# A change to a kernel

A Trainium2 kernel in Tile for eight cores. Each change is traced through the code before it is run; then its result is given, and at the end why.

## The inputs

From the reference program:

~~~python
kernel_name = 'mk_flamingo_gated_d1_seqx_r2_3557a7'
~~~

The reference program's inputs, by name, type and shape, before any split over the cores:

~~~text
x: bfloat16 [16, 512, 512]
ctx_1024: bfloat16 [16, 512, 512]
g_xattn: bfloat16 [1]
g_ffn: bfloat16 [1]
L0_xattn_Wq: bfloat16 [512, 1024]
L0_xattn_Wk: bfloat16 [512, 1024]
L0_xattn_Wv: bfloat16 [512, 1024]
L0_xattn_Wo: bfloat16 [1024, 512]
L0_ffn_W_r: bfloat16 [512, 512]
L0_ffn_W_k: bfloat16 [512, 512]
L0_ffn_W_v: bfloat16 [512, 512]
L0_ffn_mu_r: bfloat16 [512]
L0_ffn_mu_k: bfloat16 [512]
~~~

## The kernel

This version passes the check below.

~~~python
from concourse import mybir
import concourse.bass as bass
from concourse.libnrt import PhysicalAddress, get_dma_mask_from_physical, logical_to_physical_core_id
F32 = mybir.dt.float32
BF = mybir.dt.bfloat16
I32 = mybir.dt.int32
AF = mybir.ActivationFunctionType
ALU = mybir.AluOpType
B = 2
S = 512
D = 512
H = 16
NP = 8
VW = 66
EPS = 1e-5
CLAMP = 60.0
SUM_LO, SUM_HI = 1e-18, 1e25
def input_shard_spec():
    ax = ("core_a", "core_b", "hbm")
    return {"x": (ax, None, None), "ctx_1024": (ax, None, None)}
def kernel(tc, ins, outs):
    nc = tc.nc
    out = outs[0]
    x_d, c_d = ins["x"], ins["ctx_1024"]
    groups = [list(range(8))]
    with (
        tc.sbuf_pool(name="const", bufs=1) as cst,
        tc.sbuf_pool(name="work", bufs=2) as wk,
        tc.sbuf_pool(name="recv", bufs=1) as rp,
        tc.psum_pool(name="ps_s", bufs=2) as ps_s,
        tc.psum_pool(name="ps_m", bufs=2) as ps_m,
        tc.psum_pool(name="ps_o", bufs=1) as ps_o,
        tc.psum_pool(name="ps_t", bufs=1) as ps_t,
    ):
        x_sb = [cst.tile([128, 4, D], BF, name=f"x{b}") for b in range(B)]
        c_sb = [wk.tile([128, 4, D], BF, name="raw", bufs=3) for b in range(B)]
        wq = cst.tile([128, 4, 1024], BF, name="wq")
        wk_ = cst.tile([128, 4, 1024], BF, name="wk_")
        wv = cst.tile([128, 4, 1024], BF, name="wv")
        wo = cst.tile([128, 8, D], BF, name="wo")
        wfrT = cst.tile([128, 4, 4, 128], BF, name="wfrT")
        wfkT = cst.tile([128, 4, 4, 128], BF, name="wfkT")
        wfvT = cst.tile([128, 4, 4, 128], BF, name="wfvT")
        def load_act(dst, src, b, lo=0, hi=4):
            nc.sync.dma_start(out=dst[:, lo:hi, :],
                              in_=src[b].rearrange("(t p) d -> p t d", p=128)[:, lo:hi, :])
        def load_w(dst, name, lo=None, hi=None):
            src = ins[name].rearrange("(c p) n -> p c n", p=128)
            if lo is None:
                nc.sync.dma_start(out=dst[:], in_=src)
            else:
                nc.sync.dma_start(out=dst[:, :, lo:hi], in_=src[:, :, lo:hi])
        load_act(c_sb[0], c_d, 0, 0, 2)
        load_act(c_sb[0], c_d, 0, 2, 4)
        load_w(wk_, "L0_xattn_Wk", 0, 256)
        load_act(x_sb[0], x_d, 0)
        load_w(wk_, "L0_xattn_Wk", 256, 512)
        load_w(wq, "L0_xattn_Wq", 0, 512)
        load_w(wv, "L0_xattn_Wv", 0, 512)
        load_w(wk_, "L0_xattn_Wk", 512, 1024)
        load_w(wq, "L0_xattn_Wq", 512, 1024)
        load_w(wv, "L0_xattn_Wv", 512, 1024)
        mu = cst.tile([128, 2, 4], BF, name="mu")
        g_raw = cst.tile([128, 2], BF, name="g_raw")
        wfk = wk.tile([128, 4, D], BF, name="raw", bufs=3)
        load_w(wfk, "L0_ffn_W_k")
        load_act(c_sb[1], c_d, 1)
        load_act(x_sb[1], x_d, 1)
        load_w(wo, "L0_xattn_Wo")
        nc.sync.dma_start(out=mu[:, 0, :], in_=ins["L0_ffn_mu_r"].rearrange("(c p) -> p c", p=128))
        nc.sync.dma_start(out=mu[:, 1, :], in_=ins["L0_ffn_mu_k"].rearrange("(c p) -> p c", p=128))
        nc.sync.dma_start(out=g_raw[:, 0:1], in_=ins["g_xattn"][:].partition_broadcast(128))
        nc.sync.dma_start(out=g_raw[:, 1:2], in_=ins["g_ffn"][:].partition_broadcast(128))
        wfr = wk.tile([128, 4, D], BF, name="raw", bufs=3)
        load_w(wfr, "L0_ffn_W_r")
        wfv = wk.tile([128, 4, D], BF, name="raw", bufs=3)
        load_w(wfv, "L0_ffn_W_v")
        ident = cst.tile([128, 128], BF, name="ident")
        nc.gpsimd.memset(ident[:], 1.0)
        nc.gpsimd.affine_select(ident[:], ident[:], [[-1, 128]], ALU.is_equal, 0.0,
                                base=0, channel_multiplier=1)
        power = cst.tile([128, 4], F32, name="power")
        nc.gpsimd.memset(power[:], -0.5)
        vaug = [cst.tile([128, 4, H, VW], BF, name=f"vaug{b}") for b in range(B)]
        nc.gpsimd.memset(vaug[0][:, :, :, 64:66], 1.0)
        band = cst.tile([128, 2, 384], BF, name="band")
        nc.gpsimd.memset(band[:], 8.0 * CLAMP)
        for lo, sgn in ((0, -1), (256, 1)):
            blk = band[:, :, lo:lo + 128]
            nc.gpsimd.affine_select(blk, blk, [[0, 2], [sgn, 128]], ALU.is_ge, -16384.0,
                                    base=0, channel_multiplier=-sgn)
        nc.gpsimd.memset(vaug[1][:, :, :, 64:66], 1.0)
        every = [rp.tile([128, 7, D], BF, name=f"every{i}") for i in range(3)]
        every += [rp.tile([128, 7, D // 2], BF, name=f"half{i}") for i in range(2)]
        for e in every:
            nc.gpsimd.memset(e[:].rearrange("p r d -> p (r d)").bitcast(F32), 0.0)
        ones = cst.tile([128, 128], BF, name="ones")
        nc.gpsimd.memset(ones[:], 1.0)
        flags = cst.tile([128, 8, 4], F32, name="flags")
        flag = cst.tile([128, 1], I32, name="flag")
        mub = cst.tile([128, 2, 4, 128], BF, name="mub")
        gt = cst.tile([128, 2], F32, name="gt")
        mu32 = cst.tile([128, 4], F32, name="mu32")
        rcs = cst.tile([128, 32, 4], F32, name="rcs")
        def small_consts():
            nc.scalar.activation(gt[:], g_raw[:], AF.Tanh)
            nc.gpsimd.tensor_scalar(gt[:, 1:2], gt[:, 1:2], 0.5, None, ALU.mult)
            for p in range(3, NP):
                nc.gpsimd.tensor_scalar(wo[:, p, :], wo[:, p, :], gt[:, 0:1], None, ALU.mult)
            nc.gpsimd.tensor_copy(mu32[:], mu[:, 0, :])
            nc.gpsimd.tensor_copy(mub[:], mu[:].unsqueeze(3).to_broadcast([128, 2, 4, 128]))
        def gate_ops():
            for p in range(3):
                yield nc.vector.tensor_scalar(wo[:, p, :], wo[:, p, :], gt[:, 0:1], None, ALU.mult)
        def rstd_ops(var, n, res):
            h = wk.tile([128, n], F32, name=f"nv{n}", bufs=3)
            y = wk.tile([128, n], F32, name=f"ny{n}", bufs=4)
            res.append(y)
            nc.gpsimd.tensor_scalar(h[:], var, EPS, None, ALU.add)
            yield nc.gpsimd.tensor_tensor(y[:], h[:], power[:, 0:n], ALU.pow)
        def transpose_block(dst, src, on_act=False, wide=False):
            if wide:
                pt = ps_m.tile([128, 512], F32, name="pm")[:].bitcast(BF)
            else:
                pt = ps_t.tile([128, 512], BF, name="pt")
            for c in range(4):
                nc.tensor.transpose(pt[:, c * 128:(c + 1) * 128], src[:, c * 128:(c + 1) * 128], ident[:])
            res = pt[:, 0:512].rearrange("p (c t) -> p c t", c=4)
            if on_act:
                nc.scalar.activation(dst, res, AF.Copy)
            else:
                nc.vector.tensor_copy(dst, res)
        def stats(mv, src):
            st = wk.tile([128, 6], F32, name="st")
            nc.vector.bn_stats(st[:], src)
            nc.vector.bn_aggr(mv, st[:])
        cT = [None] * B
        xnT = [None] * B
        def flip_many(dst, srcs, pt, act, scale=None):
            for k, src in enumerate(srcs):
                for c in range(4):
                    o = k * 512 + c * 128
                    nc.tensor.transpose(pt[:, o:o + 128], src[:, c * 128:(c + 1) * 128], ident[:])
            n = len(srcs)
            res = pt.rearrange("p (t c q) -> p t c q", t=n, c=4)
            if act:
                nc.scalar.activation(dst[:, 0:act], res[:, 0:act], AF.Copy, scale=1.0 if scale is None else scale)
            if act < n:
                nc.vector.tensor_copy(dst[:, act:n], res[:, act:n])
        def flip_pair(dst, srcs, act, scale=None):
            pt = ps_m.tile([128, 512], F32, name="pm")[:].bitcast(BF)
            flip_many(dst, srcs, pt, act, scale)
        def prep_c(b, t):
            if cT[b] is None:
                cT[b] = wk.tile([128, 4, 4, 128], BF, name="cT")
            flip_pair(cT[b][:, t:t + 2], [c_sb[b][:, t + k, :] for k in range(2)], 2)
        mv4 = {}
        def prep_x_ops(b, t, g=2):
            mv = wk.tile([128, g, 2], F32, name=f"mv{g}", bufs=2)
            sts = []
            for k in range(g):
                st = wk.tile([128, 6], F32, name="st", bufs=4)
                yield nc.vector.bn_stats(st[:], x_sb[b][:, t + k, :])
                sts.append(st)
            for k in range(g):
                yield nc.vector.bn_aggr(mv[:, k, :], sts[k][:])
            res = []
            for k in range(0, g, 2):
                mvs[b, t + k] = (mv[:, k:k + 2, :], res, k)
            yield from rstd_ops(mv[:, :, 1], g, res)
        mvs = {}
        def norm_x_ops(b, t):
            mv, (rs,), o = mvs[b, t]
            xn = wk.tile([128, 2, D], BF, name="xn2")
            mvs[b, t] = xn
            for k in range(2):
                yield nc.vector.tensor_scalar(xn[:, k, :], x_sb[b][:, t + k, :], mv[:, k, 0:1], rs[:, o + k:o + k + 1],
                                              ALU.subtract, ALU.mult)
        def prep_x(b, t, act=1):
            if xnT[b] is None:
                xnT[b] = wk.tile([128, 4, 4, 128], BF, name="xnT")
            xn = mvs.pop((b, t))
            flip_pair(xnT[b][:, t:t + 2], [xn[:, k, :] for k in range(2)], act)
        def transpose_weight(raw, dst, t, scale=None, act=2):
            flip_pair(dst[:, t:t + 2], [raw[:, t + k, :] for k in range(2)], act, scale)
        def proj_v(b, t, n):
            pm = ps_m.tile([128, 512], F32, name="pm")
            for c in range(4):
                nc.tensor.matmul(pm[:], lhsT=cT[b][:, t, c, :],
                                 rhs=wv[:, c, n * 512:(n + 1) * 512], start=c == 0, stop=c == 3)
            nc.scalar.activation(vaug[b][:, t, n * 8:(n + 1) * 8, 0:64],
                                 pm[:].rearrange("p (h d) -> p h d", h=8), AF.Copy)
        kT, qT = {}, {}
        def proj(dst, nm, w, src, b, p):
            pm = ps_m.tile([128, 512], F32, name="pm")
            for c in range(4):
                nc.tensor.matmul(pm[:].rearrange("p (t q) -> p t q", t=4), lhsT=w[:, c, p * 128:(p + 1) * 128],
                                 rhs=src[b][:, :, c, :],
                                 start=c == 0, stop=c == 3)
            t = wk.tile([128, S], BF, name=nm, bufs=12)
            nc.scalar.activation(t[:], pm[:], AF.Copy)
            dst[b, p] = t
        def proj_k(b, p):
            proj(kT, "kT", wk_, cT, b, p)
        def proj_q(b, p):
            proj(qT, "qT", wq, xnT, b, p)
        def kblocks(i):
            return [j for j in (i - 1, i, i + 1) if 0 <= j < 4]
        def scores(b, i, p):
            js = kblocks(i)
            w = 128 * len(js)
            k, q = kT[b, p], qT[b, p]
            sp = ps_s.tile([128, 2, 512], F32, name="sp")
            for n, j in enumerate(js):
                for h in range(2):
                    nc.tensor.matmul(sp[:, h, n * 128:(n + 1) * 128],
                                     lhsT=k[64 * h:64 * h + 64, j * 128:(j + 1) * 128],
                                     rhs=q[64 * h:64 * h + 64, i * 128:(i + 1) * 128], start=True, stop=True)
            return sp
        def clamp(b, i, p, sp):
            w = 128 * len(kblocks(i))
            sc = wk.tile([128, 2, 384], F32, name="sc", bufs=3)
            off = 128 if i == 0 else 0
            nc.vector.scalar_tensor_tensor(sc[:, :, 0:w], sp[:, :, 0:w], -8.0 * CLAMP,
                                           band[:, :, off:off + w], ALU.max, ALU.min)
            return sc
        def expo(b, i, p, sc):
            w = 128 * len(kblocks(i))
            PT = wk.tile([128, 2, 384], BF, name="PT", bufs=4)
            nc.scalar.activation(PT[:, :, 0:w], sc[:, :, 0:w], AF.Exp, scale=0.125)
            return PT
        ons, pos, ots = {}, {}, {}
        def attend(b, i, p, PT):
            js = kblocks(i)
            r = b * 4 + i
            if p == 0:
                ons[r] = wk.tile([128, 1024], BF, name="on", bufs=2)
            if p % 2 == 0:
                pos[r] = ps_o.tile([128, 4, 65], F32, name="po")
            po = pos[r]
            for h in range(2):
                for n, j in enumerate(js):
                    nc.tensor.matmul(po[:, 2 * (p % 2) + h, :], lhsT=PT[:, h, n * 128:(n + 1) * 128],
                                     rhs=vaug[b][:, j, 2 * p + h, 0:65],
                                     start=n == 0, stop=n == len(js) - 1)
        def recip(b, i, p):
            r = b * 4 + i
            nc.vector.reciprocal(rcs[:, r * 4 + p // 2, :].unsqueeze(2), pos[r][:, :, 64:65])
        def scale(b, i, p):
            r = b * 4 + i
            g = p // 2
            rc = rcs[:, r * 4 + g, :].unsqueeze(2)
            nc.vector.tensor_tensor(ons[r][:, g * 256:(g + 1) * 256].rearrange("p (h d) -> p h d", h=4),
                                    pos[r][:, :, 0:64], rc.to_broadcast([128, 4, 64]), ALU.mult)
        def flip_on(r, half):
            if half == 0:
                ots[r] = wk.tile([128, 8, 128], BF, name="ot", bufs=2)
            transpose_block(ots[r][:, 4 * half:4 * half + 4, :], ons[r][:, 512 * half:512 * half + 512], on_act=True)
        x1s = {}
        x2T = {}
        mixed, kss, sgs = {}, {}, {}
        def out_proj(b, t, part=(0, 8)):
            r = b * 4 + t
            if part[0] == 0:
                pms[r] = ps_m.tile([128, 512], F32, name="pm")
            for p in range(*part):
                nc.tensor.matmul(pms[r][:], lhsT=ots[r][:, p, :], rhs=wo[:, p, :],
                                 start=p == 0, stop=p == NP - 1)
        pms, xns = {}, {}
        def norm2_ops(b, t):
            r = b * 4 + t
            x1 = wk.tile([128, D], F32, name="x1", bufs=3)
            x1s[r] = x1
            yield nc.vector.tensor_tensor(x1[:], pms.pop(r)[:], x_sb[b][:, t, :], ALU.add)
            st = wk.tile([128, 6], F32, name="st", bufs=4)
            yield nc.vector.bn_stats(st[:], x1[:])
            mv = wk.tile([128, 2], F32, name="mv1", bufs=4)
            yield nc.vector.bn_aggr(mv[:], st[:])
            res = []
            yield from rstd_ops(mv[:, 1:2], 1, res)
            xn = wk.tile([128, D], BF, name="xn", bufs=2)
            xns[r] = xn
            yield nc.vector.tensor_scalar(xn[:], x1[:], mv[:, 0:1], res[0][:], ALU.subtract, ALU.mult)
        def turn(b, t):
            r = b * 4 + t
            x2 = wk.tile([128, 4, 130], BF, name="x2T", bufs=2)
            if t == 0:
                nc.gpsimd.memset(x2[:, :, 0:2], 0.0)
            else:
                nc.vector.tensor_copy(x2[:, :, 0:2], x2T[r - 1][:, :, 128:130])
            transpose_block(x2[:, :, 2:130], xns.pop(r)[:], on_act=True, wide=r >= 4)
            x2T[r] = x2
        def mix_ops(b, t):
            r = b * 4 + t
            cur = x2T[r][:, :, 2:130]
            prv = x2T[r][:, :, 1:129]
            df = wk.tile([128, 4, 128], BF, name="df", bufs=2)
            yield nc.vector.tensor_tensor(df[:], cur, prv, ALU.subtract)
            xr = wk.tile([128, 4, 128], BF, name="xr", bufs=2)
            xk = wk.tile([128, 4, 128], BF, name="xk", bufs=2)
            if r >= 5:
                yield nc.vector.tensor_tensor(xk[:], df[:], mub[:, 1], ALU.mult)
                yield nc.vector.tensor_tensor(xk[:], xk[:], prv, ALU.add)
            else:
                nc.gpsimd.tensor_tensor(xk[:], df[:], mub[:, 1], ALU.mult)
                nc.gpsimd.tensor_tensor(xk[:], xk[:], prv, ALU.add)
            nc.gpsimd.tensor_tensor(xr[:], df[:], mub[:, 0], ALU.mult)
            nc.gpsimd.tensor_tensor(xr[:], xr[:], prv, ALU.add)
            mixed[r] = (xr, xk)
        def ffn_k(b, t):
            xr, xk = mixed[b * 4 + t]
            pk = ps_m.tile([128, 512], F32, name="pm")
            for n in range(4):
                for c in range(4):
                    nc.tensor.matmul(pk[:, n * 128:(n + 1) * 128], lhsT=wfkT[:, n, c, :],
                                     rhs=xk[:, c, :], start=c == 0, stop=c == 3)
            ks = wk.tile([128, 512], BF, name="ks")
            ka = wk.tile([128, 512], F32, name="ka", bufs=1)
            nc.scalar.activation(ka[:], pk[:], AF.Relu)
            nc.scalar.activation(ks[:], ka[:], AF.Square)
            kss[b * 4 + t] = ks
        def ffn_r(b, t):
            xr, xk = mixed[b * 4 + t]
            pr = ps_m.tile([128, 512], F32, name="pm")
            for c in range(4):
                nc.tensor.matmul(pr[:].rearrange("p (t q) -> p t q", t=4), lhsT=xr[:, c, :], rhs=wfrT[:, :, c, :],
                                 start=c == 0, stop=c == 3)
            sg = wk.tile([128, D], F32, name="sg")
            nc.scalar.activation(sg[:], pr[:], AF.Tanh, scale=0.5)
            sgs[b * 4 + t] = sg
        def ffn_v(b, t):
            ks = kss.pop(b * 4 + t)
            pv = ps_m.tile([128, 512], F32, name="pm")
            for c in range(4):
                nc.tensor.matmul(pv[:].rearrange("p (t q) -> p t q", t=4), lhsT=ks[:, c * 128:(c + 1) * 128],
                                 rhs=wfvT[:, :, c, :], start=c == 0, stop=c == 3)
            pms[b * 4 + t] = pv
        def finish_ops(b, t):
            sg, pv = sgs.pop(b * 4 + t), pms.pop(b * 4 + t)
            x1 = x1s[b * 4 + t]
            if t < 3:
                yield nc.vector.scalar_tensor_tensor(sg[:], sg[:], 1.0, pv[:], ALU.add, ALU.mult)
                y = wk.tile([128, D], BF, name="y")
                ys[b * 4 + t] = y
                yield nc.gpsimd.tensor_tensor(y[:], sg[:], x1[:], ALU.add)
                return
            y = wk.tile([128, D], BF, name="y")
            ys[b * 4 + t] = y
            eng = nc.vector if b else nc.gpsimd
            for h in range(2):
                cols = slice(h * 256, h * 256 + 256)
                yield nc.vector.scalar_tensor_tensor(sg[:, cols], sg[:, cols], 1.0, pv[:, cols], ALU.add, ALU.mult)
                yield eng.tensor_tensor(y[:, cols], sg[:, cols], x1[:, cols], ALU.add)
        ys = {}
        outv = out.rearrange("(r b) s d -> b s r d", r=8)
        def gather(cc, b, t, y):
            rows = slice(t * 128, (t + 1) * 128)
            parts = [(t, 0, D)] if t < 3 else [(3, 0, 256), (4, 256, 512)]
            if t == 3:
                nc.scalar.dma_start(out=outv[b, rows, 0, :], in_=y[:])
            for arm in tc.SwitchCoreId([mybir.EngineType.Pool, mybir.EngineType.SP], n=256):
                first = arm.logical - arm.logical % 8
                phys = [logical_to_physical_core_id(first + r, arm.node_id_4, trn_type="TRN2") for r in range(8)]
                masks = [get_dma_mask_from_physical(p, phys[0]) for p in phys]
                r = arm.logical % 8
                if r:
                    to = PhysicalAddress.from_phys(phys[0])
                    for n, lo, hi in parts:
                        cc.remote_dma(every[n][:, r - 1, :], y[:, lo:hi], remote_sem=cc.sems[n], pid=to.pnc,
                                      routing_id=to.rid, dma_engine_mask=masks[r])
                else:
                    if t == 0:
                        cc.wait_entry_barrier(synchronizes=[e[:] for e in every])
                    inc = sum(bin(m).count("1") for m in masks[1:])
                    for n, lo, hi in parts:
                        cc.wait_inc(cc.sems[n], inc, acquire=[every[n][:]])
                    if t < 3:
                        nc.sync.dma_start(out=outv[b, rows, 0, :], in_=y[:])
                    for n, lo, hi in parts:
                        nc.sync.dma_start(out=outv[b, rows, 1:8, lo:hi], in_=every[n][:])
        mine = cst.tile([128, 4], F32, name="mine")
        def check_sums():
            ext = wk.tile([128, 2], F32, name="ext", bufs=1)
            sums = rcs[:].rearrange("p a b -> p (a b)")
            yield nc.vector.tensor_reduce(ext[:, 0:1], sums, mybir.AxisListType.X, ALU.max)
            yield nc.vector.tensor_reduce(ext[:, 1:2], sums, mybir.AxisListType.X, ALU.min)
            yield nc.vector.tensor_scalar(ext[:, 0:1], ext[:, 0:1], 1.0 / SUM_LO, None, ALU.is_gt)
            yield nc.vector.scalar_tensor_tensor(mine[:], ext[:, 1:2].to_broadcast([128, 4]), 1.0 / SUM_HI,
                                           ext[:, 0:1].to_broadcast([128, 4]), ALU.is_lt, ALU.add)
        def share_flag(cc):
            cc.remote_dma_broadcast_einops(flags[:], mine[:], remote_sem=cc.sems[5], repeat="R p f -> S p R f")
        def gathers():
            for b in range(B):
                yield
                shared = [e[:] for e in every] + ([flags[:]] if b else [])
                with tc.collective(replica_groups=groups, shared_outs=shared, sems=5 + b,
                                   stream=f"post{b}") as cc:
                    for t in range(4):
                        if t:
                            yield
                        if b and t == 1:
                            share_flag(cc)
                        gather(cc, b, t, ys.pop(b * 4 + t))
                        if b and t == 3:
                            cc.wait_inc(cc.sems[5], 16, acquire=[flags[:]])
            yield
        gath = gathers()
        next(gath)
        NU = 64
        units = [(r // 4, r % 4, p) for r in range(8) for p in range(NP)]
        Z, M, ends = {}, {}, set()
        def put(where, n, *fs):
            where.setdefault(n, []).extend(fs)
        def micro(n, gen, plan):
            for k, count in enumerate(plan):
                put(M, n + k, *[lambda: next(gen, None)] * count)
        def warm(k):
            pt = ps_t.tile([128, 512], BF, name="pt")
            for _ in range(k):
                nc.tensor.transpose(pt[:, 0:128], ident[:], ident[:])
        last = {}
        def flip_half(dst, src, pt, act):
            for c in range(2):
                nc.tensor.transpose(pt[:, c * 128:(c + 1) * 128], src[:, c * 128:(c + 1) * 128], ident[:])
            res = pt[:, 0:256].rearrange("p (c t) -> p c t", c=2)
            if act:
                nc.scalar.activation(dst, res, AF.Copy)
            else:
                nc.vector.tensor_copy(dst, res)
        def last_out(lo, hi):
            for p in range(lo, hi):
                nc.tensor.matmul(x1s[7], lhsT=ots[7][:, p, :], rhs=wo[:, p, :], start=False, stop=p == NP - 1)
        def last_rounds():
            u, v = units[62:64]
            turn(1, 2)
            x1 = x1s[7] = ps_s.tile([128, 2, 512], F32, name="sp")[:, 0, :]
            spare = ps_s.tile([128, 2, 512], F32, name="sp")
            turned = spare[:, 0, :].bitcast(BF)
            ots[7] = wk.tile([128, 8, 128], BF, name="ot", bufs=2)
            flip_many(ots[7][:, 0:4, :].unsqueeze(1), [ons[7][:, 0:512]], spare[:, 1, 0:256].bitcast(BF), 1)
            nc.tensor.matmul(x1, lhsT=ident[:], rhs=x_sb[1][:, 3, :], start=True, stop=False)
            attend(*u, PTs.pop(u))
            attend(*v, PTs.pop(v))
            flip_half(ots[7][:, 4:6, :], ons[7][:, 512:768], ps_t.tile([128, 512], BF, name="pt"), True)
            mix6 = mix_ops(1, 2)
            next(mix6)
            recip(*v)
            scale(*v)
            next(mix6)
            last_out(0, 2)
            flip_half(ots[7][:, 6:8, :], ons[7][:, 768:1024], turned, False)
            last_out(2, 8)
            for _ in mix6:
                pass
            for _ in finish_ops(1, 1):
                pass
            ffn_k(1, 2)
            ffn_r(1, 2)
            x2 = wk.tile([128, 4, 130], BF, name="x2T", bufs=2)
            nc.vector.tensor_copy(x2[:, :, 0:2], x2T[6][:, :, 128:130])
            for _ in check_sums():
                pass
            st = wk.tile([128, 6], F32, name="st", bufs=4)
            nc.vector.bn_stats(st[:], x1)
            mv = wk.tile([128, 2], F32, name="mv1", bufs=4)
            nc.vector.bn_aggr(mv[:], st[:])
            res = []
            for _ in rstd_ops(mv[:, 1:2], 1, res):
                pass
            next(gath)
            xn = wk.tile([128, D], BF, name="xn", bufs=2)
            for h in range(2):
                cols = slice(h * 256, h * 256 + 256)
                nc.vector.tensor_scalar(xn[:, cols], x1[:, cols], mv[:, 0:1], res[0][:], ALU.subtract, ALU.mult)
            for h in range(2):
                flip_half(x2[:, 2 * h:2 * h + 2, 2:130], xn[:, h * 256:h * 256 + 256],
                          turned if h else ps_t.tile([128, 512], BF, name="pt"), False)
            ffn_v(1, 2)
            df = wk.tile([128, 4, 128], BF, name="df", bufs=2)
            xr = wk.tile([128, 4, 128], BF, name="xr", bufs=2)
            xk = wk.tile([128, 4, 128], BF, name="xk", bufs=2)
            halves = [slice(0, 2), slice(2, 4)]
            prvs = [x2[:, cs, 1:129] for cs in halves]
            for cs, prv in zip(halves, prvs):
                nc.vector.tensor_tensor(df[:, cs], x2[:, cs, 2:130], prv, ALU.subtract)
            for cs in halves:
                nc.vector.tensor_tensor(xk[:, cs], df[:, cs], mub[:, 1, cs], ALU.mult)
            for cs, prv in zip(halves, prvs):
                nc.vector.tensor_tensor(xk[:, cs], xk[:, cs], prv, ALU.add)
            for c in range(4):
                nc.scalar.activation(xr[:, c], df[:, c], AF.Copy, scale=mu32[:, c:c + 1])
            sg, x1b = sgs.pop(6), x1s[6]
            y = ys[6] = wk.tile([128, D], BF, name="y")
            nc.vector.scalar_tensor_tensor(sg[:], sg[:], 1.0, pms.pop(6)[:], ALU.add, ALU.mult)
            nc.gpsimd.tensor_tensor(y[:, 0:256], sg[:, 0:256], x1b[:, 0:256], ALU.add)
            nc.vector.tensor_tensor(xr[:], xr[:], x2[:, :, 1:129], ALU.add)
            nc.vector.tensor_tensor(y[:, 256:512], sg[:, 256:512], x1b[:, 256:512], ALU.add)
            next(gath)
            ks = wk.tile([128, 512], BF, name="ks")
            ka = wk.tile([128, 512], F32, name="ka", bufs=1)
            for h, pk in enumerate((ps_m.tile([128, 512], F32, name="pm"), spare[:, 1, :])):
                cols = slice(h * 256, h * 256 + 256)
                for n in range(2):
                    for c in range(4):
                        nc.tensor.matmul(pk[:, n * 128:(n + 1) * 128], lhsT=wfkT[:, 2 * h + n, c, :],
                                         rhs=xk[:, c, :], start=c == 0, stop=c == 3)
                nc.scalar.activation(ka[:, cols], pk[:, 0:256], AF.Relu)
            for h in range(2):
                cols = slice(h * 256, h * 256 + 256)
                nc.vector.tensor_tensor(ks[:, cols], ka[:, cols], ka[:, cols], ALU.mult)
            sg = wk.tile([128, D], F32, name="sg")
            parts = [slice(0, 256), slice(256, 512)]
            for h, cols in enumerate(parts):
                pr = ps_m.tile([128, 512], F32, name="pm")[:, 0:256]
                for c in range(4):
                    nc.tensor.matmul(pr.rearrange("p (t q) -> p t q", t=2), lhsT=xr[:, c, :],
                                     rhs=wfrT[:, 2 * h:2 * h + 2, c, :], start=c == 0, stop=c == 3)
                nc.scalar.activation(sg[:, cols], pr, AF.Tanh, scale=0.5)
            y = ys[7] = wk.tile([128, D], BF, name="y")
            pvs = [ps_m.tile([128, 512], F32, name="pm")[:, 0:256], spare[:, 0, 0:256]]
            for h, pv in enumerate(pvs):
                for c in range(4):
                    nc.tensor.matmul(pv.rearrange("p (t q) -> p t q", t=2), lhsT=ks[:, c * 128:(c + 1) * 128],
                                     rhs=wfvT[:, 2 * h:2 * h + 2, c, :], start=c == 0, stop=c == 3)
            for cols, pv in zip(parts, pvs):
                nc.vector.scalar_tensor_tensor(sg[:, cols], sg[:, cols], 1.0, pv, ALU.add, ALU.mult)
                nc.vector.tensor_tensor(y[:, cols], sg[:, cols], x1[:, cols], ALU.add)
            next(gath)
        L = lambda f, *a: (lambda: f(*a))
        K, Q, V = (lambda b, p: L(proj_k, b, p)), (lambda b, p: L(proj_q, b, p)), (lambda b, t, h: L(proj_v, b, t, h))
        W = lambda raw, dst, t, act=2: L(transpose_weight, raw, dst, t, gt[:, 1:2] if raw is wfv else None, act)
        plan = {
            0: (Q(0, 2), Q(0, 3), K(0, 4), Q(0, 4)),
            1: (K(0, 5), Q(0, 5), V(0, 0, 1)),
            2: (K(0, 6), Q(0, 6), K(0, 7), Q(0, 7)),
            3: (V(0, 1, 1), V(0, 2, 0), L(prep_c, 1, 0), L(prep_c, 1, 2), small_consts),
            4: (V(0, 2, 1), L(prep_x, 1, 0, 0), L(prep_x, 1, 2, 2), W(wfk, wfkT, 0)),
            5: (W(wfk, wfkT, 2, 0), K(1, 0)),
            6: (V(0, 3, 0), W(wfr, wfrT, 0, 0)),
            7: (V(0, 3, 1), W(wfr, wfrT, 2, 0), K(1, 1)),
            8: (W(wfv, wfvT, 0), Q(1, 0), Q(1, 1), W(wfv, wfvT, 2)),
            9: (K(1, 2), Q(1, 2)),
            10: (K(1, 3), Q(1, 3)),
            12: (K(1, 4), Q(1, 4)),
            13: (K(1, 5), Q(1, 5), V(1, 0, 0)),
            14: (V(1, 1, 0),),
            15: (K(1, 6),),
            16: (Q(1, 6), K(1, 7)),
            17: (Q(1, 7), V(1, 0, 1)),
            18: (V(1, 1, 1),),
            19: (V(1, 2, 0),),
            20: (V(1, 2, 1),),
            23: (V(1, 3, 0),),
            24: (V(1, 3, 1),),
        }
        for d, work in plan.items():
            put(Z, d, *work)
        micro(1, prep_x_ops(1, 0), (12,))
        micro(2, norm_x_ops(1, 0), (2,))
        micro(2, prep_x_ops(1, 2), (12,))
        micro(3, norm_x_ops(1, 2), (2,))
        micro(5, gate_ops(), (3,))
        for r in range(8):
            b, t = r // 4, r % 4
            n = 4 * r
            if r < 7:
                Z.setdefault(n + 3, []).insert(1, L(flip_on, r, 0))
            if r < 7:
                if r >= 5:
                    n -= 1
                put(Z, n + 5, L(flip_on, r, 1))
                put(Z, n + 6, L(out_proj, b, t))
                micro(n + 7, norm2_ops(b, t), (3, 2))
            if r < 6:
                Z.setdefault(n + 9, []).insert(0, L(turn, b, t))
                micro(n + 10, mix_ops(b, t), (4,))
                if r == 5:
                    put(Z, n + 11, lambda: None, L(ffn_k, b, t))
                    put(Z, n + 12, L(ffn_r, b, t), L(ffn_v, b, t))
                else:
                    Z.setdefault(n + 11, []).extend([L(ffn_k, b, t), L(ffn_r, b, t)])
                    put(Z, n + 12, L(ffn_v, b, t))
            if r < 5:
                micro(n + 13, finish_ops(b, t), (4 if t == 3 else 2,))
                ends.add(n + 13)
        E = mybir.EngineType
        with tc.manual_schedule(engines={E.PE, E.Activation, E.DVE, E.Pool}):
            warm(24)
            cT[0] = wk.tile([128, 4, 4, 128], BF, name="cT")
            for t in (0, 2):
                pt = ps_s.tile([128, 2, 512], F32, name="sp")[:, 0, :].bitcast(BF)
                flip_many(cT[0][:, t:t + 2], [c_sb[0][:, t + k, :] for k in range(2)], pt, 2 - t)
            for _ in prep_x_ops(0, 0, 4):
                pass
            for t in (0, 2):
                for _ in norm_x_ops(0, t):
                    pass
            for p in range(4):
                proj_k(0, p)
            proj_v(0, 0, 0)
            proj_v(0, 1, 0)
            prep_x(0, 0, 2)
            prep_x(0, 2, 0)
            proj_q(0, 0)
            proj_q(0, 1)
            PTs, ahead, late = {}, [], []
            for d in range(32):
                now = units[2 * d:2 * d + 2]
                prev = units[2 * d - 2:2 * d] if d else []
                sps = [ahead.pop() if ahead else scores(*now[0]), scores(*now[1])]
                todo = list(Z.get(d, ()))
                small = list(M.get(d, ()))
                def one():
                    if small:
                        small.pop(0)()
                scs = []
                for u, sp in zip(now, sps):
                    scs.append(clamp(*u, sp))
                    while late:
                        late.pop(0)()
                    one()
                if now:
                    PTs[now[0]] = expo(*now[0], scs[0])
                if todo:
                    todo.pop(0)()
                for u in prev:
                    attend(*u, PTs.pop(u))
                if prev:
                    recip(*prev[1])
                    one()
                    scale(*prev[1])
                while small and d < 20:
                    one()
                if now:
                    PTs[now[1]] = expo(*now[1], scs[1])
                for f in [lambda: None] + todo:
                    f()
                    if 19 < d < 31 and not ahead and units[2 * d + 2][0::2] in qT:
                        ahead.append(scores(*units[2 * d + 2]))
                late = small
                if d in ends or d == 31:
                    for f in late:
                        f()
                    late = []
                if d in ends:
                    next(gath)
            last_rounds()
        bad = wk.tile([128, 1], BF, name="bad", bufs=1)
        nc.vector.tensor_reduce(bad[:], flags[:], mybir.AxisListType.XY, ALU.max)
        cnt = ps_s.tile([128, 2, 512], F32, name="sp")
        nc.tensor.matmul(cnt[:, 0, 0:1], lhsT=ones[:], rhs=bad[:], start=True, stop=True)
        nc.vector.tensor_copy(flag[:], cnt[:, 0, 0:1])
        again = nc.values_load(flag[0:1, 0:1], min_val=0, max_val=256)
        def true_max_scores(b, i, p):
            js = kblocks(i)
            w = 128 * len(js)
            k, q = kT[b, p], qT[b, p]
            sp = ps_s.tile([128, 2, 512], F32, name="sp")
            for h in range(2):
                nc.tensor.matmul(sp[:, h, 0:w], lhsT=q[64 * h:64 * h + 64, i * 128:(i + 1) * 128],
                                 rhs=k[64 * h:64 * h + 64, js[0] * 128:js[0] * 128 + w], start=True, stop=True)
            sc = wk.tile([128, 2, 384], F32, name="sc", bufs=3)
            nc.vector.tensor_copy(sc[:, :, 0:w], sp[:, :, 0:w])
            for j, sgn in ((i - 1, 1), (i + 1, -1)):
                if 0 <= j < 4:
                    lo = 0 if j < i else w - 128
                    blk = sc[:, :, lo:lo + 128]
                    nc.gpsimd.affine_select(blk, blk, [[0, 2], [sgn, 128]], ALU.is_ge, -3e38,
                                            base=0, channel_multiplier=-sgn)
            mx = wk.tile([128, 2], F32, name="mx", bufs=1)
            nc.vector.tensor_reduce(mx[:], sc[:, :, 0:w], mybir.AxisListType.X, ALU.max)
            nc.vector.tensor_scalar(mx[:], mx[:], -0.125, None, ALU.mult)
            P = wk.tile([128, 2, 384], BF, name="PT", bufs=4)
            PT = wk.tile([128, 2, 384], BF, name="PT", bufs=4)
            for h in range(2):
                nc.scalar.activation(P[:, h, 0:w], sc[:, h, 0:w], AF.Exp, bias=mx[:, h:h + 1], scale=0.125)
                pt = ps_t.tile([128, 512], BF, name="pt")
                for n in range(len(js)):
                    nc.tensor.transpose(pt[:, n * 128:(n + 1) * 128], P[:, h, n * 128:(n + 1) * 128], ident[:])
                nc.vector.tensor_copy(PT[:, h, 0:w], pt[:, 0:w])
            return PT
        def drain(ops):
            for _ in ops:
                pass
        def all_again():
            for b in range(B):
                cT[b] = xnT[b] = None
                raw = wk.tile([128, 4, D], BF, name="raw", bufs=3)
                load_act(raw, c_d, b)
                c_sb[b] = raw
                for t in (0, 2):
                    prep_c(b, t)
                    drain(prep_x_ops(b, t))
                    drain(norm_x_ops(b, t))
                    prep_x(b, t)
                for p in range(NP):
                    proj_k(b, p)
                    proj_q(b, p)
                for t in range(4):
                    r = b * 4 + t
                    for p in range(NP):
                        attend(b, t, p, true_max_scores(b, t, p))
                        if p % 2:
                            recip(b, t, p)
                            scale(b, t, p)
                    flip_on(r, 0)
                    flip_on(r, 1)
                    out_proj(b, t)
                    drain(norm2_ops(b, t))
                    turn(b, t)
                    drain(mix_ops(b, t))
                    ffn_k(b, t)
                    ffn_r(b, t)
                    ffn_v(b, t)
                    drain(finish_ops(b, t))
                    y = ys.pop(r)
                    rows = slice(t * 128, (t + 1) * 128)
                    for half in range(2):
                        cols = slice(half * 256, half * 256 + 256)
                        part = wk.tile([128, 4, 128], BF, name="df", bufs=2)[:, 0:2, :].rearrange("p a b -> p (a b)")
                        nc.vector.tensor_copy(part, y[:, cols])
                        wide = wk.tile([128, 4, D], BF, name="raw", bufs=3)
                        got = wide[:].rearrange("p a d -> p (a d)").rearrange("p (r d) -> p r d", r=8)
                        with tc.collective(replica_groups=groups, shared_outs=[got], sems=1) as cc:
                            cc.remote_dma_broadcast_einops(got, part, remote_sem=cc.sems[0],
                                                           repeat="R p f -> S p R f")
                            cc.wait_inc(cc.sems[0], 16, acquire=[got])
                        nc.sync.dma_start(out=outv[b, rows, :, cols], in_=got)
        with tc.If(again > 0):
            all_again()
~~~

## The check

Each version is built for the chip and then run in the instruction-level simulator with its race detector on. The run must end, and the outputs must be finite and agree with the reference within bounds. A version can fail by a data race, a semaphore race, a deadlock, NaN or inf, wrong values, a read of memory that it has not written, or a refusal by the build. The simulator fills memory that was never written with NaN and refuses most reads of bytes that still belong to an earlier tile. Tile gives a tile its slot at its first write; tiles of one tag take their slots in the order in which the code first writes them, while other ready work may be reordered; a deadlock over slots is found when the kernel is built.

## Change 1, to the kernel above

~~~diff
--- before.py
+++ after.py
@@ -627,7 +627,8 @@
                     attend(*u, PTs.pop(u))
                 if prev:
                     recip(*prev[1])
-                    one()
+                    if d < 20:
+                        one()
                     scale(*prev[1])
                 while small and d < 20:
                     one()
@@ -638,10 +639,8 @@
                     if 19 < d < 31 and not ahead and units[2 * d + 2][0::2] in qT:
                         ahead.append(scores(*units[2 * d + 2]))
                 late = small
-                if d in ends or d == 31:
-                    for f in late:
-                        f()
-                    late = []
+                while late and (d == 31 or d == 25 or (d in ends and (d - 13) // 4 not in ys)):
+                    late.pop(0)()
                 if d in ends:
                     next(gath)
             last_rounds()
~~~

### Trace

1. The diff, in order.
 - Hunk 1: the `one()` between `recip(*prev[1])` and `scale(*prev[1])` runs only for `d < 20`. Later rounds consume two entries of `small` instead of three.
 - Hunk 2: the full flush of `late` at `d in ends or d == 31` becomes a loop that empties it at 25 and 31. At other ends it stops once `ys` holds key `(d-13)//4`.
 - No tile, shape, tag or semaphore is new. Only emission order moves, touching `pm`, `df`/`xr`/`xk`, `x1`, `y` and Pool order around `next(gath)`.

2. Contents of `M` from 20 on. `norm2_ops` for r=3 puts 2 at 20. `finish_ops` r=2 puts 2 at 21. `mix_ops` r=3 puts 4 at 22. `norm2` r=4 puts 3 at 23 and 2 at 24. `finish` r=3 puts 4 at 25. Round 26 has `mix` r=4 (4), then `norm2` r=5 (3); 27 has 2 more. Round 28 is empty. Round 29 has `finish` r=4 (2), then `mix` r=5 (4). `norm2` r=6 puts 3 at 30 and 2 at 31. `ends` is {13, 17, 21, 25, 29}. Below 20, `while small and d < 20` still drains everything, so 13 and 17 do not change.

3. Does `ys.pop` always find a key whose bytes are all written? At 21, two `one()` calls run both steps of `finish` r=2; the second sets `ys[2]` and emits the add. At 29 the first two entries do the same for `ys[4]`. For r=3, `finish_ops` sets `ys` at the first step, before the data, so a test on the key alone would stop early. There `d == 25` empties the list: steps 1 and 2 run after the clamps, 3 and 4 in the flush, and then `gather` pops `ys[3]`. All 512 columns have writers emitted before the DMA.

4. Do generators stay in order across rounds? At 23, `x1` and `bn_stats` run; `bn_aggr` goes late. At 24, `while late: late.pop(0)()` precedes `one()`, so `bn_aggr` comes first, then the power and `xn`. `turn(1, 0)` at 25 finds `xns[4]`. At 26, `mix` r=4 takes df on its first step and finishes on its second, setting `mixed[4]`. Two empty calls and three `norm2` steps for r=5 pass to 27, which then runs the last two; `turn` r=5 at 28 finds `xns[5]`.

5. Round 29 leaves four `mix` r=5 steps late, because key 4 is present. Does `ffn_k(1, 1)` see them? Its list at 30 is `lambda: None, L(ffn_k, b, t)`. The late steps run after the first clamp of 30: df, xk multiply, xk add, then both Pool operations and `mixed[5]`. All precede the todo list. DVE needs no later PE result for these steps, so no cycle forms.

6. At 30, `norm2` r=6 gets two steps; `bn_aggr` follows at 31 after the first clamp, then two more finish `xn`. `turn(1, 2)` in `last_rounds` finds `xns[6]`. The flush at 31 has nothing left.

7. PSUM tag `pm` has two slots. At 24, `proj_v(1, 3, 1)` and then `ffn_v(0, 3)` take them. At 25, `turn(1, 0)` is wide and takes one after the projection's ACT copy, and `out_proj(1, 1)` follows. The second-half read of `pv` now comes after `out_proj` in the text. Can that block for ever? The turned tile is released by an ACT copy emitted earlier. Even if the slot of `pv` were the one needed, its DVE read sits behind only the clamps, `recip` and `scale`, none fed by `out_proj`. PE would stall, DVE would proceed, and the slot would free. The order is kept by Tile's release waits.

8. Other slots. `x1` has three: r=6 at 30 reuses r=3's, last read in the flush at 25. `x2T` r=5 is read by `mix` at 30, before `last_rounds` takes that slot. `df`, `xr` and `xk` keep allocation order r=4, r=5, last.

9. Pool at 29: the xr operations for r=5 now follow `gather(cc, 1, 0, ...)`. On core 0 they stand behind `wait_inc`. The peers' sends need their own `ys[4]`, written before; neither they nor core 0's entry into the collective needs this xr. The wait ends, and `ffn_r(1, 1)` at 31 then gets xr.

10. Nothing found changes a value or leaves an ordering cycle. The riskiest move is the late `pv` read at 25 against `out_proj`, closed by DVE's independence from that matmul and the earlier release of the turned tile. The forecast is a pass.

Verdict before the run: it passes the check (chance of passing: 90 in 100).

### Result

The version passed the check.

## Why change 1 passed

A near version read memory that it had not written, or went out of bounds:

~~~text
concourse.bass_interp.WorkerFailure: Worker process crashed during simulation: 2 (exit code 1), 3 (exit code 1), 4 (exit code 1), 5 (exit code 1), 6 (exit code 1), 7 (exit code 1), 8 (exit code 1)
Worker 2 raised RuntimeError: Attempt to read data for sbuf tensor y_2963 (id: 271) accessed memory that's potentially conflicting with
- y_1829 (line 343, id: 207)
(The other workers' errors are in this exception's `raised`, and on stderr.)
~~~

From that version to this one:

~~~diff
--- before.py
+++ after.py
@@ -640,5 +640,5 @@
                         ahead.append(scores(*units[2 * d + 2]))
                 late = small
-                while late and (d == 31 or (d in ends and (d - 13) // 4 not in ys)):
+                while late and (d == 31 or d == 25 or (d in ends and (d - 13) // 4 not in ys)):
                     late.pop(0)()
                 if d in ends:
~~~

The weakest place is round 25. `finish_ops` for r=3 takes the `t == 3` path, where `ys[b * 4 + t] = y` runs at the first step, before any column of `y` is written. With the third `one()` gone, round 25 runs two of the four steps: the product and the add for columns 0 to 255. The two steps for columns 256 to 511 go to `late`. `(d - 13) // 4` is 3 and `ys` already has that key, so the key test alone would stop the flush, and `next(gath)` would send a half-written tile.

The added `d == 25` empties `late` first, so both adds precede every read in `gather`.

The near version lacks only that term. Its message reports a read of `y_2963` on bytes potentially conflicting with `y_1829`. Likely these are the r=3 tile and the r=1 tile: tag `y` has two slots, so r=3 reuses the slot of r=1. The message does not name the reading instruction.

At rounds 21 and 29 the key test is sound, because the second step emits the whole add. The rule is in the code: among the tiles of `finish_ops`, a key in `ys` proves that every write is emitted on the `t < 3` path only.

On a chip. No chip run of this version is shown, and a pass in the simulator leaves that open.

The trace in hindsight. The forecast was right. Step 3 decided it: it found that `finish_ops` sets the key before the data for r=3 and that `d == 25` completes all 512 columns.

Step 9 is false in "On core 0 they stand behind `wait_inc`". By default that call only declares a coming count and holds no engine; later accesses to the buffers in `acquire=` wait. The r=5 Pool operations are therefore not held by it. In step 7, "behind only the clamps, `recip` and `scale`" leaves out the first-half product of `finish_ops`, which also precedes that read on DVE; `out_proj` does not feed it either, so the conclusion stands.

The other counts recompute correctly, among them the four late `mix_ops` steps at round 29 and the five carried from 26 to 27. The pass settles, for the simulator, step 7's doubt about `out_proj` needing the slot of `pv` before its second-half read.

To carry over. When a flush before a send is made conditional on a dictionary key, check for each producer path whether the key is set before or after the last write of the tile, and count the steps run by then.
